# Background work of the shared-shift attention pass: pacing, split PE pieces, PSUM bank use, and where the softmax sums are checked

A Trainium2 kernel in Tile, reviewed for correctness before it was run.

## The reference

~~~python
import numpy as np
import jax
import jax.numpy as jnp
def _softmax(x, axis=-1):
    return jax.nn.softmax(x, axis=axis)
def _gelu(x):
    return jax.nn.gelu(x, approximate=True)
def _silu(x):
    return jax.nn.silu(x)
def _sigmoid(x):
    return jax.nn.sigmoid(x)
def _layernorm(x, axis=-1, eps=1e-05):
    m = jnp.mean(x, axis=axis, keepdims=True)
    v = jnp.var(x, axis=axis, keepdims=True)
    return (x - m) / jnp.sqrt(v + eps)
def _scatter_add(tgt, idx, src, axis=0):
    return tgt.at[idx].add(src)
def _segment_sum(src, seg, n):
    return jax.ops.segment_sum(src, seg, n)
kernel_name = 'mk_sandwich_d1_jaxref_r4_7a4c79'
def setup_inputs(seed: int=0):
    np.random.seed(seed)
    _w = jnp.asarray
    def _L0_attn_setup():
        import jax, jax.numpy as jnp
        import numpy as np
        B, N, D = (8, 256, 256)
        H = 16
        HD = D // H
        key = jax.random.key(seed)
        ks = jax.random.split(key, 5)
        s = 0.02
        return {'x': jax.random.normal(ks[0], (B, N, D), dtype=jnp.float32), 'w_attn': jax.random.normal(ks[1], (D, 3 * D), dtype=jnp.float32) * s, 'b_attn': jnp.zeros((3 * D,), dtype=jnp.float32), 'w_proj': jax.random.normal(ks[2], (D, D), dtype=jnp.float32) * s, 'b_proj': jnp.zeros((D,), dtype=jnp.float32)}
    _L0_attn_in = _L0_attn_setup()
    def _L0_ffn_setup():
        import jax, jax.numpy as jnp
        import numpy as np
        D_IN, D_HID = (256, 1024)
        def _ternary(key, shape):
            return jax.random.randint(key, shape, -1, 2).astype(jnp.float32)
        def _tlin(x, w, s):
            return jnp.einsum('bsi,oi->bso', x, w) * s
        key = jax.random.key(seed)
        ks = jax.random.split(key, 12)
        inv = lambda fan: 1.0 / np.sqrt(fan).astype(np.float32)
        return {'x': jax.random.normal(ks[0], (4, 512, D_IN), dtype=jnp.float32), 'w1_w': _ternary(ks[1], (D_HID, D_IN)), 'w1_s': jax.random.uniform(ks[2], (D_HID,), dtype=jnp.float32) * inv(D_IN), 'w2_w': _ternary(ks[3], (D_HID, D_IN)), 'w2_s': jax.random.uniform(ks[4], (D_HID,), dtype=jnp.float32) * inv(D_IN), 'h1_w': _ternary(ks[5], (D_HID, D_HID)), 'h1_s': jax.random.uniform(ks[6], (D_HID,), dtype=jnp.float32) * inv(D_HID), 'h2_w': _ternary(ks[7], (D_HID, D_HID)), 'h2_s': jax.random.uniform(ks[8], (D_HID,), dtype=jnp.float32) * inv(D_HID), 'w3_w': _ternary(ks[9], (D_IN, D_HID)), 'w3_s': jax.random.uniform(ks[10], (D_IN,), dtype=jnp.float32) * inv(D_HID)}
    _L0_ffn_in = _L0_ffn_setup()
    _d = {'L0_attn_x': _L0_attn_in['x'], 'L0_attn_w_attn': _L0_attn_in['w_attn'], 'L0_attn_b_attn': _L0_attn_in['b_attn'], 'L0_attn_w_proj': _L0_attn_in['w_proj'], 'L0_attn_b_proj': _L0_attn_in['b_proj'], 'L0_ffn_w1_w': _L0_ffn_in['w1_w'], 'L0_ffn_w1_s': _L0_ffn_in['w1_s'], 'L0_ffn_w2_w': _L0_ffn_in['w2_w'], 'L0_ffn_w2_s': _L0_ffn_in['w2_s'], 'L0_ffn_h1_w': _L0_ffn_in['h1_w'], 'L0_ffn_h1_s': _L0_ffn_in['h1_s'], 'L0_ffn_h2_w': _L0_ffn_in['h2_w'], 'L0_ffn_h2_s': _L0_ffn_in['h2_s'], 'L0_ffn_w3_w': _L0_ffn_in['w3_w'], 'L0_ffn_w3_s': _L0_ffn_in['w3_s']}
    _x0 = _d['L0_attn_x']
    _d['L0_attn_x'] = jax.random.normal(jax.random.fold_in(jax.random.key(seed), 1), (1, 4096, 256), dtype=_x0.dtype)
    del _x0
    return _d
def reference(L0_attn_x, L0_attn_w_attn, L0_attn_b_attn, L0_attn_w_proj, L0_attn_b_proj, L0_ffn_w1_w, L0_ffn_w1_s, L0_ffn_w2_w, L0_ffn_w2_s, L0_ffn_h1_w, L0_ffn_h1_s, L0_ffn_h2_w, L0_ffn_h2_s, L0_ffn_w3_w, L0_ffn_w3_s):
    def _L0_attn_ref(x, w_attn, b_attn, w_proj, b_proj):
        import jax, jax.numpy as jnp
        import numpy as np
        B, N, D = (8, 256, 256)
        H = 16
        HD = D // H
        b, n, d = x.shape
        hd = d // H
        scale = hd ** (-0.5)
        qkv = x @ w_attn + b_attn
        q, k, v = jnp.split(qkv, 3, axis=-1)
        q = q.reshape(b, n, H, hd).transpose(0, 2, 1, 3)
        k = k.reshape(b, n, H, hd).transpose(0, 2, 1, 3)
        v = v.reshape(b, n, H, hd).transpose(0, 2, 1, 3)
        logits = jnp.einsum('bhqd,bhkd->bhqk', q, k) * scale
        causal = jnp.tril(jnp.ones((n, n), dtype=bool))
        logits = jnp.where(causal[None, None, :, :], logits, -jnp.inf)
        weights = jax.nn.softmax(logits, axis=-1)
        out = jnp.einsum('bhqk,bhkd->bhqd', weights, v)
        out = out.transpose(0, 2, 1, 3).reshape(b, n, d)
        return out @ w_proj + b_proj
    def _L0_ffn_ref(x, w1_w, w1_s, w2_w, w2_s, h1_w, h1_s, h2_w, h2_s, w3_w, w3_s):
        import jax, jax.numpy as jnp
        import numpy as np
        D_IN, D_HID = (256, 1024)
        def _ternary(key, shape):
            return jax.random.randint(key, shape, -1, 2).astype(jnp.float32)
        def _tlin(x, w, s):
            return jnp.einsum('bsi,oi->bso', x, w) * s
        h = jax.nn.silu(_tlin(x, w1_w, w1_s)) * _tlin(x, w2_w, w2_s)
        h = jax.nn.gelu(_tlin(h, h1_w, h1_s), approximate=False)
        h = jax.nn.gelu(_tlin(h, h2_w, h2_s), approximate=False)
        return _tlin(h, w3_w, w3_s)
    x = L0_attn_x
    x = x + _layernorm(_L0_attn_ref(_layernorm(x, axis=-1), L0_attn_w_attn, L0_attn_b_attn, L0_attn_w_proj, L0_attn_b_proj), axis=-1)
    x = x + _layernorm(_L0_ffn_ref(_layernorm(x, axis=-1), L0_ffn_w1_w, L0_ffn_w1_s, L0_ffn_w2_w, L0_ffn_w2_s, L0_ffn_h1_w, L0_ffn_h1_s, L0_ffn_h2_w, L0_ffn_h2_s, L0_ffn_w3_w, L0_ffn_w3_s), axis=-1)
    return x
_drawn_inputs = setup_inputs
def setup_inputs(seed=0):
    import zlib
    import numpy as np
    out = dict(_drawn_inputs(seed))
    spreads = {'L0_attn_b_attn': (0.0, 0.1), 'L0_attn_b_proj': (0.0, 0.1)}
    factors = {}
    for name, (base, spread) in spreads.items():
        noise = np.random.default_rng([zlib.crc32(name.encode()), seed]).standard_normal(out[name].shape)
        drawn = base * np.exp(spread * noise) if base else spread * noise
        out[name] = jnp.asarray(drawn.astype(out[name].dtype))
    for name, factor in factors.items():
        out[name] = (out[name] * factor).astype(out[name].dtype)
    return out
~~~

## The kernel before

This version passed the check below.

Parts that the change does not touch are left out, as marked.

~~~python
from collections import deque
from contextlib import ExitStack
from itertools import chain, cycle
import concourse.bass as bass
import concourse.tile as tile
from concourse import mybir
from concourse._compat import with_exitstack
from concourse.masks import make_identity
F32 = mybir.dt.float32
F32R = mybir.dt.float32r
AF = mybir.ActivationFunctionType
ALU = mybir.AluOpType
AX = mybir.AxisListType
PSUM = bass.MemoryType.PSUM
P = 128
QB = 512
NT = QB // P
NEG = -1.0e30
EPS = 1e-5
LEAST = 2.0**-12
RISE = 24.0
LAG = 2
EARLY = 2
LEAD = 3
class Background:
    BESIDE, PE, ACT, HEAD = "beside", "pe", "act", "head"
    def __init__(self, beside=lambda: None):
        self.work = deque()
        self.beside = beside
        self.at = 0
    def piece(self, gen):
        done = next(gen, False)
        while done == self.BESIDE:
            self.beside()
            done = next(gen, False)
        return done
    def add(self, name, gen, size, products=0):
        self.work.append([name, gen, size, True, products])
    def run(self, job):
        job[2] = max(job[2] - 1, 0)
        job[4] -= job[3] == self.PE
        job[3] = self.piece(job[1])
        if job[3] is False:
            self.work.remove(job)
        return job[3] is not False
    def step(self):
        while self.work:
            if self.run(self.work[0]):
                return
    def pace(self, left):
        for _ in range(-(-sum(size for _, _, size, *_ in self.work) // left)):
            self.step()
    def beat(self, slack, places):
        crowded = sum(job[4] for job in self.work) > places
        acts = min(slack + 1, 3) if slack else int(crowded)
        clear = True
        for job in list(self.work):
            if job[3] == self.ACT:
                while acts and job[3] == self.ACT:
                    acts -= 1
                    self.run(job)
            elif job[3] == self.PE:
                if clear and (slack or crowded):
                    self.run(job)
                    slack = crowded = 0
            elif clear or job[3] != self.HEAD:
                self.run(job)
            clear = clear and not job[4]
    def even(self, every):
        self.at += 1
        pe, act = not self.at % every, every < 3 or self.at % 2
        for job in list(self.work):
            if job[3] == self.PE:
                if pe:
                    pe = False
                    self.run(job)
            elif job[3] != self.ACT:
                self.run(job)
            elif act:
                act = False
                self.run(job)
    def finish(self, name=None):
        while self.work and (name is None or any(w[0] == name for w in self.work)):
            self.step()
@with_exitstack
# ... lines 86 to 104 left out
):
    nc = tc.nc
    S, D = x.shape
    F = w1.shape[1]
    H = 16
    HD = D // H
    HW = 32
    VW = HD + 1
    G = H // 4
    NB = S // QB
    DC = D // P
    FC = F // P
    SCALE = HD ** -0.5
    const = ctx.enter_context(tc.tile_pool(name="const", bufs=1))
    lent = []
    xpool = ctx.enter_context(tc.tile_pool(name="xpool", bufs=3))
    scratch = ctx.enter_context(
        tc.tile_pool(name="scratch", bufs=1, space=bass.MemoryType.DRAM)
    )
    stat = ctx.enter_context(tc.tile_pool(name="stat", bufs=3))
    def rows(src, j):
        return src[j * QB : (j + 1) * QB, :].rearrange("(t p) d -> p t d", p=P)
    def load_block(j, src=x):
        t = xpool.tile([P, NT, D], F32, tag="x", name=f"x{j}")
        nc.sync.dma_start(out=t, in_=rows(src, j))
        return t
    x1 = [
        scratch.tile([QB, D], F32, tag=f"x1_{j}", name=f"x1_{j}") for j in range(NB)
    ]
    xb = {j: load_block(j) for j in range(2)}
    flag = ctx.enter_context(tc.tile_pool(name="flag", bufs=1)).tile(
        [1, 2], mybir.dt.int32, tag="flag", name="flag"
    )
    checks = ctx.enter_context(tc.tile_pool(name="checks", bufs=1))
    least = checks.tile([P, G * NB], F32, tag="least", name="least")
    other = checks.tile([P, 1], F32, tag="other", name="other")
    sources = {"w1": w1, "w2": w2, "h1": h1, "h2": h2, "w3": w3}
    rounded = {
        key: scratch.tile(list(src.shape), F32, tag=f"r_{key}", name=f"r_{key}")
        for key, src in sources.items()
    }
    ident = const.tile([P, P], F32, tag="ident", name="ident")
    make_identity(nc, ident)
    nc.vector.tensor_reduce(
        other, ident.rearrange("p (h e) -> p e h", e=HW)[:, HD, :], AX.X, ALU.add
    )
    nc.vector.tensor_scalar(other, other, -1.0, 1.0, ALU.mult, ALU.add)
    neghalf = const.tile([P, NT], F32, tag="neghalf", name="neghalf")
    nc.gpsimd.memset(neghalf, -0.5)
    def layernorm_stats(src, mv, t):
        st = stat.tile([P, nc.vector.BN_STATS_DIM], F32, tag="bn", name="bn")
        nc.vector.bn_stats(st, src)
        nc.vector.bn_aggr(mv[:, t, :], st)
    def mean_of(src, mv, t):
        lent.append(True)
        junk = const.tile([P, D], F32, tag="junk", name="junk")
        nc.scalar.activation(
            junk, src, AF.Identity, scale=-1.0 / D, accum_out=mv[:, t, 0:1]
        )
    def spread_of(src, mv, t):
        lent.append(True)
        junk = const.tile([P, D], F32, tag="junk", name="junk")
        nc.scalar.activation(
            junk, src, AF.Square, bias=mv[:, t, 0:1], accum_out=mv[:, t, 1:2]
        )
    def rstd_of(mv):
        ve = stat.tile([P, NT], F32, tag="ve", name="ve")
        nc.gpsimd.tensor_scalar(ve, mv[:, :, 1], 1.0 / D, EPS, ALU.mult, ALU.add)
        rstd = stat.tile([P, NT], F32, tag="rstd", name="rstd")
# ... lines 174 to 179 left out
    def layernorm_rstd(mv):
        n = mv.shape[1]
        ve = stat.tile([P, n], F32, tag=f"ve{n}", name="ve")
        nc.vector.tensor_scalar_add(ve, mv[:, :, 1], EPS)
        rstd = stat.tile([P, n], F32, tag=f"rstd{n}", name="rstd")
# ... lines 185 to 190 left out
    pieces = ctx.enter_context(tc.tile_pool(name="pieces", bufs=1))
    def piece(tag, name, dtype=F32):
        return pieces.tile([P, QB], dtype, tag=tag, name=name)
    def weight_pieces(key, tags):
        return {
            (c, o): piece(tag, f"{key}_{c}_{o}", F32R) for (c, o), tag in tags.items()
        }
    spare = [f"{t}{i}" for t in ("wqk", "full", "hi", "lo") for i in range(2)]
    TAGS = {key: {(c, o): spare.pop(0) for c in range(DC) for o in range(2)} for key in ("w1", "w2")}
    for key, at in (("h1", 0), ("h2", FC)):
        TAGS[key] = {(c, o): f"k{at + c}_{o}" for o in range(2) for c in range(FC)}
    def load_pieces(src, tiles):
        for (c, o), t in tiles.items():
            nc.sync.dma_start(
                out=t.bitcast(F32), in_=src[c * P : (c + 1) * P, o * QB : (o + 1) * QB]
            )
    wp = const.tile([P, DC, D], F32, tag="wp", name="wp")
    bp = const.tile([P, D], F32, tag="bp", name="bp")
    weighed = [scratch.tile([G, P, QB], F32, tag=f"av_{j}", name=f"avd_{j}") for j in range(NB)]
    inverse = [scratch.tile([H, QB], F32, tag=f"inv_{j}", name=f"invd_{j}") for j in range(NB)]
    PREP, PROJECT, NORM = 26, 28, 12
    def project(j, room):
        last = j == NB - 1
        xj = room.block(j)
        nc.sync.dma_start(out=xj, in_=rows(x, j))
        sums = stat.tile([P, H * QB // P], F32, tag="sums", name=f"sums_{j}")
        heads = weighed[j].rearrange("g (h e) n -> (g h) e n", e=HW)
        nc.sync.dma_start(out=sums, in_=heads[:, HD, :].rearrange("h (a n) -> h a n", a=8))
        for _ in range(5 if 1 < j < NB - 1 else 3):
            yield True
        nc.vector.tensor_scalar(sums, sums, 1.0e-30, None, ALU.max)
        nc.vector.reciprocal(sums, sums)
        yield Background.HEAD
        nc.sync.dma_start(out=inverse[j].rearrange("h (a n) -> (h a) n", a=8), in_=sums)
        oT, inv = room.features(j)
        for c in range(DC):
            mine = slice(8 * c, 8 * (c + 1))
            nc.sync.dma_start(out=oT[:, c, :], in_=heads[mine, 0:HD, :])
            nc.sync.dma_start(
                out=inv[:, c, :],
                in_=inverse[j][mine, None, :].to_broadcast([8, HD, QB]),
            )
        for _ in range(4):
# ... lines 234 to 237 left out
        yield True
        yield Background.PE
        y = room.tokens(j)
        mv = stat.tile([P, NT, 2], F32, tag="mv", name=f"mvy_{j}")
        for half in range(0, NT, 2):
            ps = room.bank(f"py_{j}_{half}").rearrange("p (t f) -> p t f", t=2)
            for t in range(2):
                yield Background.BESIDE
                for c in range(DC):
                    nc.tensor.matmul(
                        ps[:, t, :],
                        lhsT=oT[:, c, (half + t) * P : (half + t + 1) * P],
                        rhs=wp[:, c, :],
                        start=(c == 0),
                        stop=(c == DC - 1),
                    )
            if last:
                nc.vector.tensor_tensor(
                    y[:, half : half + 2, :],
                    ps,
                    bp[:, None, :].to_broadcast([P, 2, D]),
                    ALU.add,
                )
                for t in range(half, half + 2):
                    layernorm_stats(y[:, t, :], mv, t)
            else:
                lent.append(True)
                nc.scalar.copy(y[:, half : half + 2, :], ps)
                nc.gpsimd.tensor_tensor(
                    y[:, half : half + 2, :],
                    y[:, half : half + 2, :],
                    bp[:, None, :].to_broadcast([P, 2, D]),
                    ALU.add,
                )
            yield Background.PE if half < NT - 2 else Background.ACT
        if not last:
            for t in range(NT):
                mean_of(y[:, t, :], mv, t)
# ... lines 276 to 287 left out
    def norm_block(j, room, done, early=None):
# ... lines 289 to 295 left out
        mv = stat.tile([P, NT, 2], F32, tag="mv", name=f"mvf_{j}")
# ... lines 297 to 314 left out
    ALL_ENGINES = {
# ... lines 316 to 321 left out
    def load_scale(pool, src, tag):
        s = pool.tile([P, FC], F32, tag=tag, name=tag)
# ... lines 324 to 329 left out
    def attention(shared):
        xT0, W = [], {}
        if not shared:
            xb.clear()
            xb.update({j: load_block(j) for j in range(2)})
        with ExitStack() as actx:
            aw = actx.enter_context(tc.tile_pool(name="aw", bufs=1))
            kv = actx.enter_context(tc.tile_pool(name="kv", bufs=1))
            wk2 = actx.enter_context(tc.tile_pool(name="wk2", bufs=2))
            wk1 = actx.enter_context(tc.tile_pool(name="wk1", bufs=1))
            qp = actx.enter_context(tc.tile_pool(name="qp", bufs=2 if shared else 3))
            if shared:
                top = actx.enter_context(tc.tile_pool(name="top", bufs=2))
            ep = actx.enter_context(tc.tile_pool(name="ep", bufs=7 if shared else 5))
            ps_s = actx.enter_context(
                tc.tile_pool(name="ps_s", bufs=3 if shared else 2, space=PSUM)
            )
            ps_av = actx.enter_context(tc.tile_pool(name="ps_av", bufs=1, space=PSUM))
            ps_m = actx.enter_context(
                tc.tile_pool(name="ps_m", bufs=1 if shared else 3, space=PSUM)
            )
            def bank(name):
                return ps_m.tile([P, 512], F32, tag="m", name=name)
            def two_banks(name):
                return ps_s.tile([P, 2, QB], F32, tag="s", name=name)
            class Room:
                def bank(self, name):
                    return bank(name) if shared else two_banks(name)[:, 0, :]
                def banks(self, name):
                    if shared:
                        both = two_banks(name)
                        return [both[:, c, :] for c in range(DC)]
                    return [self.bank(f"{name}_{c}") for c in range(DC)]
                def block(self, j):
                    return xpool.tile([P, NT, D], F32, tag="x", name=f"x{j}")
                def features(self, j):
                    places = ((wk1, "o"), (const, "xT0l") if shared else (wk1, "T"))
                    return [p.tile([P, DC, QB], F32, tag=t, name=f"{t}o_{j}") for p, t in places]
                def tokens(self, j):
                    return wk1.tile([P, NT, D], F32, tag="y", name=f"y_{j}")
# ... lines 370 to 372 left out
            wv = aw.tile([P, DC, D], F32, tag="wv", name="wv")
# ... lines 374 to 376 left out
            bv = aw.tile([P, DC], F32, tag="bv", name="bv")
            nc.scalar.dma_start(out=bv, in_=b_attn[2 * D : 3 * D].rearrange("(c p) -> p c", p=P))
            bqk = aw.tile([P, 2 * DC], F32, tag="bqk", name="bqk")
            nc.scalar.dma_start(out=bqk, in_=b_attn[0 : 2 * D].rearrange("(s p) -> p s", p=P))
            nc.vector.tensor_scalar(bqk[:, 0:DC], bqk[:, 0:DC], SCALE, None, ALU.mult)
            def constants():
                two = aw.tile([P, 2], F32, tag="two", name="two")
# ... lines 384 to 389 left out
                identr = aw.tile([P, P], F32R, tag="identr", name="identr")
                nc.vector.tensor_copy(identr, ident)
                ones = [aw.tile([P, P], F32R, tag=f"ones{pr}", name=f"ones{pr}") for pr in range(2)]
                for pr in range(2):
                    nc.vector.tensor_copy(ones[pr], two[:, pr : pr + 1].to_broadcast([P, P]))
                mask = aw.tile([P, QB], F32, tag="mask", name="mask")
# ... lines 396 to 405 left out
                return ones, identr, mask
            ones, identr, mask = (None,) * 3 if shared else constants()
            nc.scalar.dma_start(out=wp, in_=w_proj.rearrange("(c p) f -> p c f", p=P))
            nc.scalar.dma_start(out=bp, in_=b_proj.partition_broadcast(P))
            vb, qT, mT, shifts = [], {}, {}, {}
            lag = 2 * LAG if shared else LAG
            halves_of = {
                (s, j): scratch.tile([H, 2, 2, HD, QB], F32, tag=f"{s}_{j}", name=f"{s}_{j}")
# ... lines 414 to 416 left out
            def features(j, s, c, engine):
                i = "qk".index(s)
                ps = room.bank(f"p{s}_{j}_{c}")
                for d in range(DC):
                    yield Background.BESIDE
                    nc.tensor.matmul(
                        ps,
                        lhsT=wqk[d][:, i * D + c * P : i * D + (c + 1) * P],
# ... lines 425 to 427 left out
                    )
                lent.append(True)
                full = piece(f"full{c % 2}", f"full{s}_{j}_{c}")
                nc.scalar.activation(
# ... lines 432 to 440 left out
                engine.tensor_tensor(lo.bitcast(F32R), full, hi.bitcast(F32R), ALU.subtract)
                for half, part in enumerate((hi, lo)):
                    for d in range(2):
                        at = (d, half) if i else (half, d)
                        nc.sync.dma_start(
                            out=halves_of[s, j][8 * c : 8 * (c + 1), at[0], at[1]], in_=part
# ... lines 447 to 454 left out
            def query(tag, name, dtype):
                return qp.tile([P, QB], dtype, tag=tag, name=name)
# ... lines 457 to 461 left out
            RING = 2 * NB
# ... lines 463 to 479 left out
            def prep(j, engine=nc.gpsimd):
                xj = xb[j] if j in xb else load_block(j)
                for _ in range(2):
                    yield True
                yield Background.ACT
                mv = stat.tile([P, NT, 2], F32, tag="mv", name=f"mv_{j}")
                ahead = j < 2
                for t in range(NT):
                    if ahead:
                        layernorm_stats(xj[:, t, :], mv, t)
                    else:
                        mean_of(xj[:, t, :], mv, t)
                        yield Background.ACT
                        spread_of(xj[:, t, :], mv, t)
                    yield Background.ACT if t < NT - 1 else True
                v_j = kv.tile([P, NT, H * VW + HD], F32, tag=f"v{j}", name=f"v{j}")
                vb.append(v_j)
                nc.gpsimd.memset(v_j[:, :, H * VW :], 0.0)
                v_heads = v_j[:, :, 0 : H * VW].rearrange("p t (h e) -> p t h e", e=VW)
                nc.gpsimd.memset(v_heads[:, :, :, HD:VW], 1.0)
                rstd = (layernorm_rstd if ahead else rstd_of)(mv)
                for t in range(NT):
                    (normalize if ahead else shift_and_scale)(
                        xj[:, t, :], xj[:, t, :], mv, rstd, t, engine
                    )
                    yield True
                for _ in range(2):
                    yield True
                yield Background.PE
                xT = xTs[j] = wk1.tile([P, DC, QB], F32, tag="T", name=f"xT_{j}")
                ps = two_banks(f"pt_{j}")
                for c in range(DC):
                    for t in range(NT):
                        nc.tensor.transpose(
                            ps[:, c, t * P : (t + 1) * P], xj[:, t, c * P : (c + 1) * P], ident
                        )
                lent.append(True)
                nc.scalar.copy(xT, ps)
                yield Background.PE
                for s in "kq":
                    for c in range(DC):
                        yield from features(j, s, c, engine)
                        yield Background.PE
                for half in range(0, NT, 2):
                    ps = room.bank(f"pv_{j}_{half}").rearrange("p (t f) -> p t f", t=2)
                    for t in range(2):
                        yield Background.BESIDE
                        for c in range(DC):
                            nc.tensor.matmul(
                                ps[:, t, :],
                                lhsT=xT[:, c, (half + t) * P : (half + t + 1) * P],
                                rhs=wv[:, c, :],
                                start=(c == 0),
                                stop=(c == DC - 1),
                            )
                    lent.append(True)
                    nc.scalar.copy(
                        v_heads[:, half : half + 2, :, 0:HD],
                        ps.rearrange("p t (h d) -> p t h d", d=HD),
                    )
                    yield Background.PE if half < NT - 2 else True
            def maxima(j, g):
                mcol = mcols[g % 2]
                neg = stat.tile([P, NT, 4], F32, tag="neg", name=f"neg_{j}_{g}")
                for t in range(NT):
                    mx = stat.tile([P, 4, NB], F32, tag="mx", name=f"mx_{j}_{g}_{t}")
# ... lines 546 to 548 left out
            class MaxUnit:
                def __init__(self, j, g, t, c, pr, n, mx, neg, mcol):
                    self.at = j, g, t, c, pr
                    self.n, self.mx, self.neg, self.mcol = n, mx, neg, mcol
                    self.ps = {h: bank(f"pm_{j}_{g}_{t}_{c}_{h}") for h in (2 * pr, 2 * pr + 1)}
                    self.diagonal = c == j
                def products(self):
# ... lines 556 to 566 left out
                def finish(self, hold=False):
# ... lines 568 to 570 left out
                    if hold:
                        h, ps = heads.pop(0)
                        held = const.tile(
# ... lines 574 to 612 left out
                    high = stat.tile([P, NT, 4], F32R, tag="high", name=f"high_{j}_{g}")
# ... lines 614 to 619 left out
                def to_rows(self):
# ... lines 621 to 630 left out
                    mrow = wk2.tile([P, QB], F32R, tag="mrow", name=f"mrow_{j}_{g}")
# ... lines 632 to 634 left out
            class ScoreUnit:
                def __init__(self, j, g, kt, pr, alone=False):
# ... lines 637 to 644 left out
                    else:
                        both = ps_s.tile([P, 2, QB], F32, tag="s", name=name)
# ... lines 647 to 668 left out
                def finish(self):
                    j, g, kt, pr = self.at
                    q0 = self.q0
                    e = ep.tile([P, 2, QB], F32, tag="e", name=f"e_{j}_{g}_{kt}_{pr}")
# ... lines 673 to 694 left out
            class Values:
# ... lines 696 to 698 left out
                def add(self, j, g, kt, q0, es, now):
                    self.queue.append((now + lag, j, g, kt, q0, es))
                def step(self, now):
                    if not self.queue or self.queue[0][0] > now:
                        return
                    _, j, g, kt, q0, es = self.queue.popleft()
                    last = NT * (j + 1) - 1
                    if self.sums:
                        nc.vector.tensor_reduce(*self.sums, AX.X, ALU.min)
                        self.sums = None
                    settled = shared and (j, g) == items[-1] and kt == NT * j - 1
                    if self.av is None:
                        self.av = ps_av.tile([P, QB], F32, tag="av", name=f"av_{j}_{g}")
                    for h in range(4):
                        o = (4 * g + h) * VW
                        nc.tensor.matmul(
                            self.av[h * HW : (h + 1) * HW, q0:],
                            lhsT=vb[kt // NT][:, kt % NT, o : o + HW],
                            rhs=es[h // 2][:, h % 2, q0:],
                            start=(kt == 0 or kt == self.again),
                            stop=(kt == last or settled),
                        )
                    if settled:
                        self.part = wk1.tile([P, QB], F32, tag="av_sb", name=f"part_{j}_{g}")
                        nc.vector.tensor_copy(self.part, self.av)
                        self.av, self.again = bank(f"av_{j}_{g}_rest"), kt + 1
                        nc.vector.tensor_reduce(least[:, -1:], self.part, AX.X, ALU.min)
                        nc.vector.tensor_reduce(close, least, AX.X, ALU.min)
                        nc.vector.tensor_scalar(close, close, LEAST, None, ALU.is_ge)
                        nc.vector.tensor_tensor(close, close, other, ALU.max)
                    if kt == last:
                        if self.part is None:
                            av_sb = wk1.tile([P, QB], F32, tag="av_sb", name=f"av_sb_{j}_{g}")
                            lent.append(True)
                            nc.scalar.copy(av_sb, self.av)
                        else:
                            av_sb = self.part
                            nc.vector.tensor_tensor(av_sb, av_sb, self.av, ALU.add)
                        self.av = None
                        nc.sync.dma_start(out=weighed[j][g], in_=av_sb)
                        if shared and (j, g) != items[-1]:
                            self.sums = least[:, j * G + g :][:, 0:1], av_sb
                        if g == G - 1 and j < NB - 1:
                            bg.add(("project", j), project(j, room), PROJECT, 2)
            if not shared:
                mcols = [aw.tile([P, NT, P], F32R, tag=f"mcol{i}", name=f"mcol{i}") for i in range(2)]
                for mcol in mcols:
                    nc.gpsimd.memset(mcol.bitcast(F32), 0.0)
            if shared:
                run, within, close = (
                    aw.tile([P, n], F32, tag=tag, name=tag)
                    for n, tag in ((2, "run"), (NB, "within"), (1, "close"))
                )
                nc.gpsimd.memset(run, -3.0e38)
            PW = 256
            fit = aw.tile([P, PW], F32, tag="fit", name="fit")
            nc.gpsimd.memset(fit, 1.0)
            def halve_weights():
                places = [
                    (key, (slice(c * P, (c + 1) * P), slice(o, o + PW)))
                    for key, src in sources.items()
                    for c in range(src.shape[0] // P)
                    for o in range(0, src.shape[1], PW)
                ]
                loaded, done = deque(), deque()
                def load(key, at):
                    w = wk2.tile([P, PW], F32, tag="wc", name="wc")
                    nc.sync.dma_start(out=w, in_=sources[key][at])
                    loaded.append(w)
                def store():
                    key, at, hi = done.popleft()
# ... lines 770 to 772 left out
                for n, (key, at) in enumerate(places):
# ... lines 774 to 778 left out
                    hi = wk2.tile([P, PW], F32R, tag="wh", name="wh")
                    nc.gpsimd.tensor_copy(hi, w)
                    nc.gpsimd.tensor_tensor(w, w, hi, ALU.subtract)
                    nc.gpsimd.tensor_scalar(w, w, 0.0, None, ALU.is_equal)
                    nc.gpsimd.tensor_tensor(fit, fit, w, ALU.mult)
                    done.append((key, at, hi))
                    yield True
                store()
            def rise_of(at, cols, name):
                rise = stat.tile([P, cols.shape[1]], F32, tag="rise", name=name)
                nc.vector.tensor_scalar(
                    rise, cols, shifts[at], RISE, ALU.add, ALU.is_le
                )
                nc.vector.tensor_reduce(within[:, at : at + 1], rise, AX.X, ALU.min)
            def next_shift(j):
                nc.vector.tensor_reduce(run[:, 1:2], mxs[j][:, 0 : 6 * NT * (j + 1)], AX.X, ALU.max)
                nc.vector.tensor_reduce(run[:, 0:1], run, AX.X, ALU.max)
                spread(run[:, 0:1], j + 1)
            def spread(col, j):
                ps = bank(f"pshift_{j}")[:, 0:P]
                nc.tensor.matmul(
                    ps, lhsT=col.to_broadcast([P, P]), rhs=ident, start=True, stop=True
                )
                shifts[j] = aw.tile([P, 1], F32, tag=f"shift{j}", name=f"shift{j}")
                nc.vector.tensor_reduce(shifts[j], ps, AX.X, ALU.max, negate=True)
            def count_unfit():
                good = stat.tile([P, 2], F32, tag="good", name="good")
                nc.vector.tensor_reduce(good[:, 0:1], fit, AX.X, ALU.min)
                nc.vector.tensor_reduce(good[:, 1:2], within, AX.X, ALU.min)
                nc.vector.tensor_tensor(good[:, 1:2], good[:, 1:2], close, ALU.mult)
                ps = two_banks("pgood")[0:1, 0, 0:2]
                nc.tensor.matmul(ps, lhsT=neghalf[:, 0:1], rhs=good, start=True, stop=True)
                nc.vector.tensor_scalar(flag, ps, -0.5 * P, None, ALU.is_gt)
            bg = Background((lambda: None) if shared else (lambda: unit_beside()))
            halving = halve_weights()
            actx.enter_context(tc.manual_schedule(engines=ALL_ENGINES))
            room = Room()
            def first_features(pts):
                xT0.extend(
                    const.tile([P, DC, QB], F32R, tag=f"xT0{p}", name=f"xT0{p}") for p in "hl"
                )
                for c in range(DC):
                    hi, lo = (t[:, c, :] for t in xT0)
                    nc.scalar.copy(hi, pts[c])
                    nc.vector.tensor_tensor(lo, pts[c], hi, ALU.subtract)
            items = [(j, g) for j in range(NB) for g in range(G)]
            count = [NT * (j + 1) for j, g in items]
            first = [sum(count[:n]) for n in range(len(items) + 1)]
            stream = (pair for item in items for pair in maxima(*item))
# ... lines 828 to 867 left out
            for n, (j, g) in enumerate(items) if shared else ():
                if n + 1 < len(items) and items[n + 1] not in qT:
                    queries(*items[n + 1])
                if g == 0:
                    mxs[j] = top.tile([P, 2 * G * NT * (j + 1)], F32, tag="mx", name=f"mx_{j}")
# ... lines 873 to 879 left out
                if (j, g) == (NB - 1, G - 2):
                    for _ in halving:
                        pass
                    bg.add(("norm", 0), norm_block(0, room, first_features), NORM)
                if (j, g) == (NB - 1, G - 1):
                    W["h1"] = weight_pieces("h1", TAGS["h1"])
                    load_pieces(rounded["h1"], W["h1"])
                for kt in range(count[n]):
                    ask(n, kt)
                    if (g, kt) == (2, 2) and j + 2 < NB:
                        bg.add(("prep", j + 2), prep(j + 2), PREP)
                    if (g, kt) == (0, 3) and j:
                        rise_of(j - 1, mxs[j - 1], f"rise_{j}")
                    units = [ScoreUnit(j, g, kt, pr) for pr in range(2)]
                    for unit in units:
                        unit.products()
                        unit.maximum()
                        if n or kt:
                            es = [*es[-1:], unit.finish()]
                        if unit is units[0]:
                            values.step(now + 1)
                    if not n and not kt:
                        nc.vector.tensor_reduce(run[:, 0:1], mxs[0][:, 0:2], AX.X, ALU.max)
                        spread(run[:, 0:1], 0)
                        es = [unit.finish() for unit in units]
                    now += 2
                    values.add(j, g, kt, max(kt - NT * j, 0) * P, es, now - 1)
                    bg.even(max(j, 1))
                    if j > 0 and kt % 4 == 2 and kt < NT * j:
                        next(halving, None)
                if g == G - 2 and j + 1 < NB:
                    next_shift(j)
            if shared:
                rise_of(NB - 1, mxs[NB - 1], "rise_last")
                values.step(now)
                now += 1
                count_unfit()
            if not shared:
                while issued < first[1] + LEAD:
                    for args in next(stream):
                        issue(MaxUnit(*args))
                    issued += 1
                rows_of(now + 4)
                for n, (j, g) in enumerate(items):
                    if n + 2 < len(items):
                        queries(*items[n + 2])
                    if g == G - 1 and j < EARLY:
                        bg.finish(("prep", j + 2))
                    if g == 1 and j > EARLY:
                        bg.finish(("prep", j + 1))
                    if (j, g) == (NB - 1, G - 2):
                        bg.add(("norm", 0), norm_block(0, room, first_features), NORM)
                    item = j, g
                    if g == G - 1:
# ... lines 934 to 937 left out
                    for kt in range(count[n]):
# ... lines 939 to 959 left out
                        now += 2
                        values.add(j, g, kt, max(kt - NT * j, 0) * P, es, now - 1)
                        rows_of(now)
                        if j < EARLY:
                            bg.pace(count[n] - kt + count[n] * max(G - 2 - g, 0))
                        else:
                            past = max(kt - NT * j, 0)
                            bg.beat(past, (NT - 1) * (G + 1 - g) - past)
                    rows_of(now + 2)
            while values.queue:
                values.step(now)
                now += 1
            bg.finish()
        return xT0, W
    def feed_forward(halves, xT0, W):
        parts = 2 if halves else 1
        with ExitStack() as fctx:
            fw = fctx.enter_context(tc.tile_pool(name="fw", bufs=1))
            f1 = fctx.enter_context(tc.tile_pool(name="f1", bufs=1))
            f2 = fctx.enter_context(tc.tile_pool(name="f2", bufs=2))
            hp = fctx.enter_context(tc.tile_pool(name="hp", bufs=2 if halves else 3))
            ps_f = fctx.enter_context(tc.tile_pool(name="ps_f", bufs=6, space=PSUM))
            ps_t = fctx.enter_context(tc.tile_pool(name="ps_t", bufs=2, space=PSUM))
            fctx.enter_context(tc.manual_schedule(engines=ALL_ENGINES))
            def single(ap):
                return ap.bitcast(F32R) if halves else ap
            class Room:
                def bank(self, name):
                    return ps_t.tile([P, QB], F32, tag="t", name=f"{name}_{parts}")
                def banks(self, name):
                    return [self.bank(f"{name}_{c}") for c in range(DC)]
                def block(self, j):
                    return f1.tile([P, NT, D], F32, tag="yf", name=f"x{j}_{parts}")
# ... lines 993 to 996 left out
                def tokens(self, j):
                    return f1.tile([P, NT, D], F32, tag="y", name=f"yn_{j}_{parts}")
            s3 = fw.tile([P, D], F32, tag="s3", name=f"s3_{parts}")
            nc.gpsimd.dma_start(out=s3, in_=w3_s.partition_broadcast(P))
            w3_r = fw.tile([P, FC, D], F32R, tag="w3", name=f"w3_{parts}")
            w3_sb = w3_r.bitcast(F32)
            room, bg = Room(), Background()
            if halves:
                tiles = {**W, "h2": weight_pieces("h2", TAGS["h2"])}
# ... lines 1006 to 1009 left out
            def weights(key, oc, kc):
# ... lines 1011 to 1013 left out
                w = f2.tile([P, FC, P], F32, tag="raw", name=f"{key}_{oc}")
# ... lines 1015 to 1017 left out
            def activations(n, name):
                return [
                    (f1 if halves and n == DC else hp).tile(
# ... lines 1021 to 1029 left out
            def chunk(dst, c, name):
                if not halves:
                    return dst[0][:, c, :]
                return f2.tile([P, QB], F32, tag="full", name=name)
# ... lines 1034 to 1047 left out
            def linear(key, ocs, src, kc, name, late=0):
                banks = [ps_f.tile([P, QB], F32, tag="f", name=f"{name}_{oc}") for oc in ocs]
# ... lines 1050 to 1083 left out
            for j in range(NB):
# ... lines 1085 to 1090 left out
                for oc in range(FC):
                    za, = linear("w1", [oc], xT, DC, f"za{parts}_{j}")
                    zb, = linear("w2", [oc], xT, DC, f"zb{parts}_{j}")
                    sl = f2.tile([P, QB], F32, tag="sl", name=f"sl{parts}_{j}_{oc}")
# ... lines 1095 to 1122 left out
                y = f1.tile([P, NT, D], F32, tag="yf", name=f"yf{parts}_{j}")
                mv = stat.tile([P, NT, 2], F32, tag="mv", name=f"mvo{parts}_{j}")
                def outputs(ts, late=0):
                    banks = {t: ps_f.tile([P, QB], F32, tag="f", name=f"pyf{parts}_{j}_{t}") for t in ts}
# ... lines 1127 to 1157 left out
def kernel(**inputs):
# ... lines 1159 to 1176 left out
    args = [
        nc.dram_tensor(k, v.shape, mybir.dt.from_np(v.dtype), kind="ExternalInput").ap()
        for k, v in arrays.items()
    ]
    args.append(nc.dram_tensor("out_0_dram", x.shape[-2:], F32, kind="ExternalOutput").ap())
# ... lines 1182 to 1186 left out
~~~

## The change

The background jobs (prep, project) should spread more evenly under the score stream. Bank-filling products are cut in two at a new HALF yield, the transposes move to the single "m" bank, and `even` gives PE and ACT one slot each per period of at most three. The softmax-sum check for all blocks but the last moves from the `av` rows to the packed `sums` tile that `project` already loads. `least` therefore shrinks to NB - 1 + G columns, and the shift broadcast takes a score bank so that it cannot meet a half-filled "m" bank.

~~~diff
--- before.py
+++ after.py
@@ -22,13 +22,14 @@
 LAG = 2
 EARLY = 2
 LEAD = 3
 class Background:
-    BESIDE, PE, ACT, HEAD = "beside", "pe", "act", "head"
+    BESIDE, PE, ACT, HEAD, HALF = "beside", "pe", "act", "head", "half"
     def __init__(self, beside=lambda: None):
         self.work = deque()
         self.beside = beside
         self.at = 0
+        self.open = None
     def piece(self, gen):
         done = next(gen, False)
         while done == self.BESIDE:
             self.beside()
@@ -44,9 +45,12 @@
             self.work.remove(job)
         return job[3] is not False
     def step(self):
         while self.work:
-            if self.run(self.work[0]):
+            job = self.open or self.work[0]
+            more = self.run(job)
+            self.open = job if job[3] == self.HALF else None
+            if more:
                 return
     def pace(self, left):
         for _ in range(-(-sum(size for _, _, size, *_ in self.work) // left)):
             self.step()
@@ -67,14 +71,15 @@
                 self.run(job)
             clear = clear and not job[4]
     def even(self, every):
         self.at += 1
-        pe, act = not self.at % every, every < 3 or self.at % 2
+        pe, act = not self.at % every, not (self.at + 1) % every
         for job in list(self.work):
-            if job[3] == self.PE:
-                if pe:
+            if job[3] in (self.PE, self.HALF):
+                if pe and self.open in (None, job):
                     pe = False
                     self.run(job)
+                    self.open = job if job[3] == self.HALF else None
             elif job[3] != self.ACT:
                 self.run(job)
             elif act:
                 act = False
@@ -135,9 +140,9 @@
     flag = ctx.enter_context(tc.tile_pool(name="flag", bufs=1)).tile(
         [1, 2], mybir.dt.int32, tag="flag", name="flag"
     )
     checks = ctx.enter_context(tc.tile_pool(name="checks", bufs=1))
-    least = checks.tile([P, G * NB], F32, tag="least", name="least")
+    least = checks.tile([P, NB - 1 + G], F32, tag="least", name="least")
     other = checks.tile([P, 1], F32, tag="other", name="other")
     sources = {"w1": w1, "w2": w2, "h1": h1, "h2": h2, "w3": w3}
     rounded = {
         key: scratch.tile(list(src.shape), F32, tag=f"r_{key}", name=f"r_{key}")
@@ -217,8 +222,10 @@
         heads = weighed[j].rearrange("g (h e) n -> (g h) e n", e=HW)
         nc.sync.dma_start(out=sums, in_=heads[:, HD, :].rearrange("h (a n) -> h a n", a=8))
         for _ in range(5 if 1 < j < NB - 1 else 3):
             yield True
+        if not last:
+            nc.vector.tensor_reduce(least[:, j : j + 1], sums, AX.X, ALU.min)
         nc.vector.tensor_scalar(sums, sums, 1.0e-30, None, ALU.max)
         nc.vector.reciprocal(sums, sums)
         yield Background.HEAD
         nc.sync.dma_start(out=inverse[j].rearrange("h (a n) -> (h a) n", a=8), in_=sums)
@@ -241,9 +248,9 @@
         mv = stat.tile([P, NT, 2], F32, tag="mv", name=f"mvy_{j}")
         for half in range(0, NT, 2):
             ps = room.bank(f"py_{j}_{half}").rearrange("p (t f) -> p t f", t=2)
             for t in range(2):
-                yield Background.BESIDE
+                yield room.within(t)
                 for c in range(DC):
                     nc.tensor.matmul(
                         ps[:, t, :],
                         lhsT=oT[:, c, (half + t) * P : (half + t + 1) * P],
@@ -352,8 +359,10 @@
                 return ps_m.tile([P, 512], F32, tag="m", name=name)
             def two_banks(name):
                 return ps_s.tile([P, 2, QB], F32, tag="s", name=name)
             class Room:
+                def within(self, n):
+                    return Background.HALF if shared and n else Background.BESIDE
                 def bank(self, name):
                     return bank(name) if shared else two_banks(name)[:, 0, :]
                 def banks(self, name):
                     if shared:
@@ -417,9 +426,9 @@
             def features(j, s, c, engine):
                 i = "qk".index(s)
                 ps = room.bank(f"p{s}_{j}_{c}")
                 for d in range(DC):
-                    yield Background.BESIDE
+                    yield room.within(d)
                     nc.tensor.matmul(
                         ps,
                         lhsT=wqk[d][:, i * D + c * P : i * D + (c + 1) * P],
                         rhs=xTs[j][:, d, :],
@@ -506,25 +515,25 @@
                 for _ in range(2):
                     yield True
                 yield Background.PE
                 xT = xTs[j] = wk1.tile([P, DC, QB], F32, tag="T", name=f"xT_{j}")
-                ps = two_banks(f"pt_{j}")
                 for c in range(DC):
+                    ps = room.bank(f"pt_{j}_{c}")
                     for t in range(NT):
                         nc.tensor.transpose(
-                            ps[:, c, t * P : (t + 1) * P], xj[:, t, c * P : (c + 1) * P], ident
+                            ps[:, t * P : (t + 1) * P], xj[:, t, c * P : (c + 1) * P], ident
                         )
-                lent.append(True)
-                nc.scalar.copy(xT, ps)
-                yield Background.PE
+                    lent.append(True)
+                    nc.scalar.copy(xT[:, c, :], ps)
+                    yield Background.PE
                 for s in "kq":
                     for c in range(DC):
                         yield from features(j, s, c, engine)
                         yield Background.PE
                 for half in range(0, NT, 2):
                     ps = room.bank(f"pv_{j}_{half}").rearrange("p (t f) -> p t f", t=2)
                     for t in range(2):
-                        yield Background.BESIDE
+                        yield room.within(t)
                         for c in range(DC):
                             nc.tensor.matmul(
                                 ps[:, t, :],
                                 lhsT=xT[:, c, (half + t) * P : (half + t + 1) * P],
@@ -722,11 +731,13 @@
                         self.part = wk1.tile([P, QB], F32, tag="av_sb", name=f"part_{j}_{g}")
                         nc.vector.tensor_copy(self.part, self.av)
                         self.av, self.again = bank(f"av_{j}_{g}_rest"), kt + 1
                         nc.vector.tensor_reduce(least[:, -1:], self.part, AX.X, ALU.min)
-                        nc.vector.tensor_reduce(close, least, AX.X, ALU.min)
+                        nc.vector.tensor_reduce(close, least[:, NB - 1 :], AX.X, ALU.min)
+                        nc.vector.tensor_tensor(close, close, other, ALU.max)
+                        nc.vector.tensor_reduce(some, least[:, 0 : NB - 1], AX.X, ALU.min)
+                        nc.vector.tensor_tensor(close, close, some, ALU.min)
                         nc.vector.tensor_scalar(close, close, LEAST, None, ALU.is_ge)
-                        nc.vector.tensor_tensor(close, close, other, ALU.max)
                     if kt == last:
                         if self.part is None:
                             av_sb = wk1.tile([P, QB], F32, tag="av_sb", name=f"av_sb_{j}_{g}")
                             lent.append(True)
@@ -735,20 +746,20 @@
                             av_sb = self.part
                             nc.vector.tensor_tensor(av_sb, av_sb, self.av, ALU.add)
                         self.av = None
                         nc.sync.dma_start(out=weighed[j][g], in_=av_sb)
-                        if shared and (j, g) != items[-1]:
-                            self.sums = least[:, j * G + g :][:, 0:1], av_sb
+                        if shared and j == NB - 1 and g < G - 1:
+                            self.sums = least[:, NB - 1 + g : NB + g], av_sb
                         if g == G - 1 and j < NB - 1:
                             bg.add(("project", j), project(j, room), PROJECT, 2)
             if not shared:
                 mcols = [aw.tile([P, NT, P], F32R, tag=f"mcol{i}", name=f"mcol{i}") for i in range(2)]
                 for mcol in mcols:
                     nc.gpsimd.memset(mcol.bitcast(F32), 0.0)
             if shared:
-                run, within, close = (
+                run, within, close, some = (
                     aw.tile([P, n], F32, tag=tag, name=tag)
-                    for n, tag in ((2, "run"), (NB, "within"), (1, "close"))
+                    for n, tag in ((2, "run"), (NB, "within"), (1, "close"), (1, "some"))
                 )
                 nc.gpsimd.memset(run, -3.0e38)
             PW = 256
             fit = aw.tile([P, PW], F32, tag="fit", name="fit")
@@ -794,9 +805,9 @@
                 nc.vector.tensor_reduce(run[:, 1:2], mxs[j][:, 0 : 6 * NT * (j + 1)], AX.X, ALU.max)
                 nc.vector.tensor_reduce(run[:, 0:1], run, AX.X, ALU.max)
                 spread(run[:, 0:1], j + 1)
             def spread(col, j):
-                ps = bank(f"pshift_{j}")[:, 0:P]
+                ps = two_banks(f"pshift_{j}")[:, 0, 0:P]
                 nc.tensor.matmul(
                     ps, lhsT=col.to_broadcast([P, P]), rhs=ident, start=True, stop=True
                 )
                 shifts[j] = aw.tile([P, 1], F32, tag=f"shift{j}", name=f"shift{j}")
@@ -903,9 +914,9 @@
                         spread(run[:, 0:1], 0)
                         es = [unit.finish() for unit in units]
                     now += 2
                     values.add(j, g, kt, max(kt - NT * j, 0) * P, es, now - 1)
-                    bg.even(max(j, 1))
+                    bg.even(min(max(j, 1), 3))
                     if j > 0 and kt % 4 == 2 and kt < NT * j:
                         next(halving, None)
                 if g == G - 2 and j + 1 < NB:
                     next_shift(j)
@@ -983,8 +994,10 @@
             fctx.enter_context(tc.manual_schedule(engines=ALL_ENGINES))
             def single(ap):
                 return ap.bitcast(F32R) if halves else ap
             class Room:
+                def within(self, n):
+                    return Background.BESIDE
                 def bank(self, name):
                     return ps_t.tile([P, QB], F32, tag="t", name=f"{name}_{parts}")
                 def banks(self, name):
                     return [self.bank(f"{name}_{c}") for c in range(DC)]
~~~

## The check

The check is the build for the chip, then a run in the instruction-level simulator with its race detector on. The run must end, and the outputs must be finite and agree with the reference within bounds. The ways it can end:

A. it passes
B. a data race: two accesses to the same memory (SBUF, PSUM or DRAM) that nothing orders, a PSUM bank conflict among them
C. a semaphore race: a wait that different increments can meet, or an increment or clear that is not ordered with a wait and can change what the wait sees
D. deadlock or hang: instructions wait on each other for ever, whether the build finds the cycle, the simulator stops, or the run times out
E. NaN or inf turns up in an output or on the way
F. wrong values: finite, but they differ from the reference by more than the check allows
G. a read of memory that was never written or still holds another tile's data, or an access out of bounds
H. the build refuses the kernel: no space, an operand or instruction that the hardware rules do not allow, or a check of the builder such as low-precision accumulation
I. the chip stops the program with an error

## The review, before the run

**The "m" bank across a HALF (highest risk).** In the shared pass `ps_m` has one buffer. Between the two halves of a piece, PE has written the bank and its ACT consumer is not yet emitted. Any other "m" tile written in that gap deadlocks.
- Other jobs are held off by `if pe and self.open in (None, job)`. `step` takes `self.open or self.work[0]`, so a `finish` closes the open half first.
- Every HALF is reached from a PE yield, so `open` is always set. After the second half, the consumer is in the same piece.
- `spread` now uses `two_banks`. At the first kt, two score units plus `pshift_0` need exactly the 3 "s" slots. Later calls come after all `unit.finish()`.
- `bank(f"av_{j}_{g}_rest")` remains on "m". It is taken when (7,3,27) is popped, near beat 574 counting `even` calls from 1. `project(6)` is added near beat 450, and its four PE pieces end near 475. No prep exists in block 7, and `norm_block` is served by `banks`, which is `two_banks` here. This is safe.

**Slots against the new pace.** Prep now needs 14 PE and 8 ACT turns. Project needs 4 PE turns and, by its size of 28, about 8 ACT turns. Block 3 is tightest: 64 beats give 21 turns of each kind, against 18 PE and 16 ACT per block.
- `y` (wk1, one buffer): `project(1)` ends near beat 109. `project(2)` first writes `y` near 114. Later gaps are wider.
- `o` and `xT0l`: each project's matmuls finish before the next project's `features`.
- `x` (three buffers): `prep(4)` loads at beat 75 and `project(0)` is done near 58. `prep(5)` loads at 131 and `project(1)` is done near 109.
- `T`: the older prep is ahead in the list and so drains first.

**Prep against its deadline.** `queries(*items[n + 1])` at (j,3) needs the features of prep j+1. `prep(4)` cannot meet that at one PE turn in three. It gets PE turns from about beat 123–126, but needs 8 by beat 145. A `bg.finish(("prep", j + 1))` ahead of that query must cover it. The unshared loop has such calls. In the shared loop the lines where one would stand are not shown. **This place deserves the least trust.**

**`least`.**
- Columns 0..6 come from `project(j)` with `not last`. Those pieces yield True, not PE or ACT, so column 6 is written about 6 beats after `project(6)` is added, long before `settled`.
- Columns 7..9 come from `least[:, NB - 1 + g : NB + g]` for g < 3, and column 10 from `least[:, -1:]`. All 11 are written before they are read.
- The reduce precedes the in-place clamp and reciprocal of `sums`, so it sees raw sums.

**The flag arithmetic.** On sum rows `other` is 0. On the rest, `max(close, other)` is at least 1. The min with `some`, whose rows are (head, chunk), followed by `is_ge LEAST` gives 0 or 1 per partition. `count_unfit` needs only all ones. This is equivalent to the old test.

**Accumulation.** A feature's d=0 and d=1 may be separated by other matmuls, but those go to other banks. As the Trainium skill's page on PSUM states, a first matmul clears written bits only in its own bank and quadrants. The `pv` and `py` groups are complete before the HALF.

**Unshared pass.** `within` returns BESIDE there, so `beat` never meets HALF. Each transpose half takes one "s" tile and is copied in its own piece. Prep has 27 runs against size 26, and `finish` covers the extra one. The extra `least` writes are not read.

**Shapes.** `ps[:, t * P : (t + 1) * P]` fits the 512-column bank. `xT[:, c, :]` is 512 wide. Both Room classes define `within`. `some` is bound whenever `settled` can hold.

Chances: A 81%, B 1%, C 1%, D 8%, E 1%, F 2%, G 3%, H 2%, I 1%.
Forecast: A.

## The result

The version deadlocked.

~~~text
DeadlockException: Deadlock detected!
Tile To_2_25705 (needed by I-25707, InstDMACopy from kernel.py::236) is waiting for a slot of tag 'T' of pool 'wk1' (bufs=1); all of that tag's slots are held by xT_4_24482.
If the tiles on a line above must be live at the same time, raise bufs= for their tag or give some of them another tag.
  line 1195, in kernel: with tile.TileContext(nc) as tc:
~~~

## The repair

A later version passed the same check. Against the failing version:

~~~diff
--- before.py
+++ after.py
@@ -518,19 +518,20 @@
                 xT = xTs[j] = wk1.tile([P, DC, QB], F32, tag="T", name=f"xT_{j}")
                 for c in range(DC):
                     ps = room.bank(f"pt_{j}_{c}")
                     for t in range(NT):
                         nc.tensor.transpose(
                             ps[:, t * P : (t + 1) * P], xj[:, t, c * P : (c + 1) * P], ident
                         )
                     lent.append(True)
                     nc.scalar.copy(xT[:, c, :], ps)
-                    yield Background.PE
+                    if shared or c == DC - 1:
+                        yield Background.PE
                 for s in "kq":
                     for c in range(DC):
                         yield from features(j, s, c, engine)
                         yield Background.PE
                 for half in range(0, NT, 2):
                     ps = room.bank(f"pv_{j}_{half}").rearrange("p (t f) -> p t f", t=2)
                     for t in range(2):
                         yield room.within(t)
                         for c in range(DC):
@@ -871,25 +872,25 @@
                 work = prep(j, (nc.vector, nc.gpsimd)[j])
                 while bg.piece(work) is not False:
                     pass
                 if j == 0:
                     for n in range(2):
                         queries(*items[n])
                         keys(*chunks[n])
             mxs = {}
             for n, (j, g) in enumerate(items) if shared else ():
+                if g == G - 1 and j + 1 < NB:
+                    bg.finish(("prep", j + 1))
                 if n + 1 < len(items) and items[n + 1] not in qT:
                     queries(*items[n + 1])
                 if g == 0:
                     mxs[j] = top.tile([P, 2 * G * NT * (j + 1)], F32, tag="mx", name=f"mx_{j}")
                     columns = iter(mxs[j][:, i : i + 1] for i in range(2 * G * NT * (j + 1)))
-                if g == G - 1 and j + 1 < NB:
-                    bg.finish(("prep", j + 1))
                 if (j, g) == (NB - 2, G - 1):
                     for key in ("w1", "w2"):
                         W[key] = weight_pieces(key, TAGS[key])
                         load_pieces(rounded[key], W[key])
                 if (j, g) == (NB - 1, G - 2):
                     for _ in halving:
                         pass
                     bg.add(("norm", 0), norm_block(0, room, first_features), NORM)
                 if (j, g) == (NB - 1, G - 1):
@@ -909,19 +910,19 @@
                             es = [*es[-1:], unit.finish()]
                         if unit is units[0]:
                             values.step(now + 1)
                     if not n and not kt:
                         nc.vector.tensor_reduce(run[:, 0:1], mxs[0][:, 0:2], AX.X, ALU.max)
                         spread(run[:, 0:1], 0)
                         es = [unit.finish() for unit in units]
                     now += 2
                     values.add(j, g, kt, max(kt - NT * j, 0) * P, es, now - 1)
-                    bg.even(min(max(j, 1), 3))
+                    bg.even(1 + j // 2 - j // 6)
                     if j > 0 and kt % 4 == 2 and kt < NT * j:
                         next(halving, None)
                 if g == G - 2 and j + 1 < NB:
                     next_shift(j)
             if shared:
                 rise_of(NB - 1, mxs[NB - 1], "rise_last")
                 values.step(now)
                 now += 1
                 count_unfit()
~~~

## Which parts matter

Each of these was run through the same check:

- the repair without its part at lines 880 to 880 (from `if n + 1 < len(items) and items[n + 1] not in qT:`) of the failing version: passed the check
- the repair without its part at lines 885 to 886 (from `if g == G - 1 and j + 1 < NB:`) of the failing version: passed the check
- the repair without its part at lines 918 to 918 (from `bg.even(min(max(j, 1), 3))`) of the failing version: passed the check
- only the part of the repair at lines 527 to 527 (from `yield Background.PE`) of the failing version: produced NaN or inf ("NonfiniteError: q_4_185 has 65536 nan elements, 100%")
- only the part of the repair at lines 880 to 880 (from `if n + 1 < len(items) and items[n + 1] not in qT:`) of the failing version: deadlocked, as before
- only the part of the repair at lines 885 to 886 (from `if g == G - 1 and j + 1 < NB:`) of the failing version: deadlocked, as before

## Why

**Which tiles.** In the attention `Room`, `features` takes its second tile from `(const, "xT0l") if shared else (wk1, "T")` and names it `f"{t}o_{j}"`. `To_2` is therefore `project(2)`'s `inv` tile in the unshared pass. Line 236 of the failing version is the `nc.sync.dma_start(` that fills `inv[:, c, :]`. `xT_4` is `prep(4)`'s `wk1.tile([P, DC, QB], F32, tag="T", ...)`. `wk1` has `bufs=1`, so the two cannot be live together.

**What kept them apart.** From j = 2 the unshared loop drives its jobs with `beat`. In `beat`, a job stopped at `HEAD` runs only under `elif clear or job[3] != self.HEAD`. `clear` falls while an earlier job still owes products: `clear = clear and not job[4]`. `job[4]` drops by one for each run that starts from a PE yield. `project`'s declared 2 equals its two PE pieces. `prep` must likewise declare a number equal to its PE pieces.

**What the change did.** Before it, `prep` had seven PE pieces: one for the transposes, four features and two value halves. The change put `yield Background.PE` inside `for c in range(DC)`, which makes eight in both passes. The diff alters no count passed to `add`. With a declared 7, `job[4]` reaches 0 after the two transpose pieces, four features and the first value half. The second value half still has to read `xT`.

**Order in the code.** First `prep(4)` writes `xT_4`. The gate then opens one piece early and `project(2)` writes `To_2`. Only later come the last reads of `xT_4`, `lhsT=xT[:, c, (half + t) * P : ...]`. So `To_2` waits for a release that depends on instructions emitted after it. Under `manual_schedule` the builder finds no way forward.

**The repair.** `if shared or c == DC - 1:` gives the unshared `prep` seven PE pieces again. That cures the deadlock at its source. With this part alone, the deadlock is gone and the run ends in `q_4_185 has 65536 nan elements, 100%`.

**The other parts.** They belong to that second fault, in the shared loop. There `queries(*items[n + 1])` stood before `bg.finish(("prep", j + 1))`. The features of `prep` now cost a turn per half, and ACT pieces in block 3 get one beat in three. At (3, 3) the query of block 4 was thus read before `prep(4)` had stored it.

- The insertion at 880 alone, or the deletion at 885–886 alone, still deadlocked.
- With line 527 in place, the early `finish` without the new pace passed. The new pace with neither the early nor the late `finish` also passed. Either cures the NaN.
- Deleting the late `finish` is tidying, since the repair without that deletion passed.

**Not settled.** The product count given to the unshared `prep` is in left-out lines, so 7 is inferred from the gate and the repair. A second cure for the deadlock may be to raise that count by one and leave the yields alone (not run). The repair without line 527, and line 918 alone, were not run. Line 918 stands in the shared loop and does not touch `beat`. The exact chain of waits from `To_2` back to the last reads of `xT_4` is not shown.

## On a chip

The tool message stops the build, so no program reaches a chip. If the same circular wait were emitted anyway, it would hang there too: the Trainium skill's page on debugging hangs lists unsatisfiable dependencies and semaphore waits as a cause. No chip run is shown.

## The review in hindsight

The step that went wrong is in the paragraph on the unshared pass: "Each transpose half takes one "s" tile and is copied in its own piece. Prep has 27 runs against size 26, and `finish` covers the extra one." It compared the total of runs with `size`, which only sets the pace. It did not compare the PE runs with `job[4]`, which is a gate.

The printed code was enough to raise the alarm. `job[4] -= job[3] == self.PE` and `clear = clear and not job[4]` make the number of PE yields part of a contract. `project`'s 2 shows that the number equals its PE pieces. A PE yield added with no count changed should have been followed up, even though the count for `prep` is in left-out lines.

The `T` line left a second gap: "the older prep is ahead in the list and so drains first." It weighed only `prep` against `prep` in the shared pass, where nothing shown contradicts it, and no line weighed `T` in the unshared pass. The expression `(const, "xT0l") if shared else (wk1, "T")` shows that the unshared `project` takes `T` as well.

The place it trusted least was a real fault. `prep(4)` is late for `queries` at (3, 3), and with the deadlock removed the run failed there with NaN. That fault did not come first, and the review still forecast A.

## What to carry to other kernels

When a generator job gains or loses a yield, recount every number kept about its yields, by kind. A count that opens a gate can deadlock the build when it is off by one. Check each caller of a shared generator separately: a split made for one pass also changed the other pass, where two kinds of job share a tag with one buffer. When pieces become more numerous, also check that each consumer stands after the `finish` that guarantees its data, since a passing order may have rested on the pace alone.
